# A change to a kernel

A Trainium2 kernel in Tile for eight cores. Each change is traced through the code before it is run; then its result is given, and at the end why.

## The inputs

From the reference program:

~~~python
kernel_name = 'mk_flamingo_gated_d1_seqx_r4_3b7e6b'
~~~

The reference program's inputs, by name, type and shape, before any split over the cores:

~~~text
x: bfloat16 [32, 112, 256]
ctx_1024: bfloat16 [32, 375, 256]
g_xattn: bfloat16 [1]
g_ffn: bfloat16 [1]
L0_xattn_Wq: bfloat16 [256, 256]
L0_xattn_bq: bfloat16 [256]
L0_xattn_Wk: bfloat16 [256, 256]
L0_xattn_bk: bfloat16 [256]
L0_xattn_Wv: bfloat16 [256, 256]
L0_xattn_bv: bfloat16 [256]
L0_xattn_Wo: bfloat16 [256, 256]
L0_xattn_bo: bfloat16 [256]
L0_ffn_w_router: bfloat16 [8, 256]
L0_ffn_w1: bfloat16 [8, 256, 352]
L0_ffn_w2: bfloat16 [8, 352, 256]
L0_ffn_w3: bfloat16 [8, 256, 352]
~~~

## The kernel

This version passes the check below.

~~~python
from concourse import bass, mybir
from concourse.kernels.custom_comms.operand import get_peer_info
from concourse.libnrt import PhysicalAddress, logical_to_physical_core_id
from concourse.bass_primitives import MemoryType
F32 = mybir.dt.float32
BF = mybir.dt.bfloat16
F16 = mybir.dt.float16
I32 = mybir.dt.int32
AF = mybir.ActivationFunctionType
OP = mybir.AluOpType
ET = mybir.EngineType
NB, T, D, KT, KP = 4, 112, 256, 3, 125
E, H = 8, 352
NC = E * H // 128
LAG = 3
def input_shard_spec():
    c = ("core_a", "core_b", "hbm")
    return {"x": (c, None, None), "ctx_1024": (c, None, None)}
def kernel(tc, ins, outs):
    nc = tc.nc
    x, ctx, out = ins["x"], ins["ctx_1024"], outs[0]
    p = "L0_xattn_"
    with (
        tc.sbuf_pool(name="const", bufs=1) as cst,
        tc.sbuf_pool(name="big", bufs=1) as big,
        tc.sbuf_pool(name="work", bufs=2) as wk,
        tc.sbuf_pool(name="small", bufs=4) as sw,
        tc.sbuf_pool(name="hidden", bufs=LAG + 2) as hp,
        tc.sbuf_pool(name="fallback", bufs=1) as fb,
        tc.tile_pool(name="dram", bufs=1, space=MemoryType.DRAM) as dr,
        tc.psum_pool(name="psS", bufs=2) as psS,
        tc.psum_pool(name="psO", bufs=1) as psO,
        tc.psum_pool(name="psM", bufs=3) as psM,
        tc.manual_schedule(engines={ET.PE, ET.Activation, ET.DVE, ET.Pool, ET.SP}),
    ):
        x_sb = big.tile([T, NB, D], BF, name="x_sb")
        ctx_sb = [big.tile([KP, KT, D], BF, name=f"ctx_sb{b}") for b in range(NB)]
        W = {n: cst.tile([128, 2, D], BF, name=n) for n in ("Wk", "Wq", "Wv", "Wo")}
        rows = cst.tile([1, 3, D], BF, name="rows")
        grow = cst.tile([1, 2], BF, name="grow")
        wr_sb = cst.tile([E, D], BF, name="wr_sb")
        w1 = cst.tile([128, 2, E * H], BF, name="w1")
        w3 = cst.tile([128, 2, E * H], BF, name="w3")
        w2 = cst.tile([128, NC, D], BF, name="w2")
        def load_w(q, n):
            q.dma_start(out=W[n][:], in_=ins[p + n].rearrange("(k p) c -> p k c", p=128))
        def load_ctx(q, b):
            q.dma_start(out=ctx_sb[b][:], in_=ctx[b].rearrange("(p k) d -> p k d", k=KT))
        def load_row(q, dst, n):
            q.dma_start(out=dst, in_=ins[n].rearrange("(o c) -> o c", o=1))
        load_ctx(nc.sync, 0)
        nc.scalar.dma_start(out=x_sb[:, 0], in_=x[0])
        load_w(nc.sync, "Wk")
        load_row(nc.scalar, rows[:, 0], p + "bq")
        load_w(nc.scalar, "Wq")
        load_w(nc.sync, "Wv")
        nc.sync.dma_start(out=x_sb[:, 1:], in_=x[1:].rearrange("b t d -> t b d"))
        load_ctx(nc.sync, 1)
        load_row(nc.sync, grow[:, 0:1], "g_xattn")
        load_row(nc.sync, grow[:, 1:2], "g_ffn")
        load_row(nc.sync, rows[:, 1], p + "bv")
        load_row(nc.sync, rows[:, 2], p + "bo")
        load_w(nc.sync, "Wo")
        nc.sync.dma_start(out=wr_sb[:], in_=ins["L0_ffn_w_router"][:, :])
        load_ctx(nc.sync, 2)
        load_ctx(nc.sync, 3)
        for e0 in range(0, E, 2):
            es = slice(e0, e0 + 2)
            for w, n in ((w1, "L0_ffn_w1"), (w3, "L0_ffn_w3")):
                for k in range(2):
                    nc.sync.dma_start(out=w[:, k, e0 * H:(e0 + 2) * H].rearrange("p (e h) -> p e h", e=2),
                                      in_=ins[n][es, k * 128:(k + 1) * 128].rearrange("e p h -> p e h"))
            if e0 % 4 == 0:
                c0 = e0 // 4 * (NC // 2)
                nc.sync.dma_start(out=w2[:, c0:c0 + NC // 2],
                                  in_=ins["L0_ffn_w2"][e0:e0 + 4].rearrange("e h d -> (e h) d").rearrange("(c p) d -> p c d", p=128))
        idb = cst.tile([128, 128], BF, name="idb")
        nc.gpsimd.memset(idb[:], 0.0)
        nc.gpsimd.affine_select(out=idb[:], in_=idb[:], compare_op=OP.not_equal, fill=1.0, base=0,
                                pattern=[[-1, 128]], channel_multiplier=1)
        pi = cst.tile([128, 1], I32, name="pi")
        nc.gpsimd.iota(pi[:], pattern=[[0, 1]], base=0, channel_multiplier=1)
        onesb = cst.tile([1, 128], BF, name="onesb")
        nc.vector.memset(onesb[:], 1.0)
        onesh = cst.tile([1, T], F16, name="onesh")
        nc.vector.memset(onesh[:], 1.0)
        mhalf = cst.tile([T, NB], F32, name="mhalf")
        nc.vector.memset(mhalf[:], -0.5)
        zb = cst.tile([128, 128], BF, name="zb")
        nc.vector.memset(zb[:], 0.0)
        ebase = cst.tile([T, E], F32, name="ebase")
        nc.vector.memset(ebase[:], 2.718281828459045)
        warm = cst.tile([T, 2], F32, name="warm")
        nc.scalar.activation(warm[:], mhalf[:, :2], AF.Exp)
        ctxT = big.tile([128, 2, NB, KT, 128], BF, name="ctxT")
        nc.vector.memset(ctxT[:, :, :, :, KP:], 0.0)
        idh = cst.tile([128, 128], F16, name="idh")
        nc.vector.tensor_copy(idh[:], idb[:])
        nc.vector.tensor_scalar(pi[:], pi[:], 4, 7, OP.arith_shift_right, OP.bitwise_and)
        msk = cst.tile([128, 8], F32, name="msk")
        for v in range(8):
            nc.vector.tensor_scalar(msk[:, v:v + 1], pi[:], float(v), 0.25, OP.is_equal, OP.mult)
        mk8 = cst.tile([128, 8, T], F16, name="mk8")
        nc.vector.tensor_copy(mk8[:], msk[:].unsqueeze(2).broadcast_to([128, 8, T]))
        kT = big.tile([128, 2, NB, KT, 128], BF, name="kT")
        V = big.tile([128, NB, KT, 16, 17], BF, name="V")
        qm = big.tile([128, NB, 2, 8, T], F16, name="qm")
        P = [[big.tile([128, 16 * T + 16], BF, name=f"P{i}{k}") for k in range(KT)] for i in range(2)]
        ssum = big.tile([T, NB, 16], F32, name="ssum")
        bad = cst.tile([1, 1], I32, name="bad")
        onesc = cst.tile([T, 128], BF, name="onesc")
        nc.gpsimd.memset(onesc[:], 1.0)
        xfb = big.tile([T, NB, D], F16, name="xfb")
        gT = big.tile([E, NB, T], BF, name="gT")
        GB = big.tile([128, NB, E, T], BF, name="GB")
        gD = [dr.tile([E, T], BF, name=f"gD{b}") for b in range(NB)]
        xb = big.tile([T, NB, D], F32, name="xb")
        x1 = big.tile([T, NB, D], F32, name="x1")
        xfT = big.tile([128, 2, NB, T], F16, name="xfT")
        wrT = cst.tile([128, 2, E], BF, name="wrT")
        mine = [big.tile([T, D], BF, name=f"mine{b}") for b in range(NB)]
        cols = cst.tile([128, 2], F32, name="cols")
        tg = cst.tile([128, 2], F32, name="tg")
        live = {}
        def ln_stats(src, tag):
            st = wk.tile([T, 6], F32, name="st" + tag)
            mv = wk.tile([T, 2], F32, name="mv" + tag)
            nc.vector.bn_stats(st[:], src)
            nc.vector.bn_aggr(mv[:], st[:])
            rs = wk.tile([T, 1], F32, name="rs" + tag)
            nc.gpsimd.tensor_scalar(rs[:], mv[:, 1:2], 1e-5, None, OP.add)
            nc.gpsimd.tensor_tensor(rs[:], rs[:], mhalf[:, :1], OP.pow)
            return mv, rs
        def ln_apply(eng, dst, src, mv, rs):
            eng.tensor_scalar(dst, src, mv[:, 0:1], rs[:, 0:1], OP.subtract, OP.mult)
        def q_ln(b):
            live["ln1", b] = ln_stats(x_sb[:, b], "a")
        def q_apply(b):
            mv, rs = live["ln1", b]
            xn = wk.tile([T, D], F16, name="xn")
            ln_apply(nc.vector, xn[:], x_sb[:, b], mv, rs)
            live["xn", b] = xn
        def q_tr(b):
            xp = psM.tile([128, 2, T], F16, name="m")
            for k in range(2):
                nc.tensor.transpose(xp[:, k], live["xn", b][:, k * 128:(k + 1) * 128], idh[:T, :T])
            xnT = wk.tile([128, 2, T], F16, name="xnT")
            nc.vector.tensor_copy(xnT[:], xp[:])
            live["xnT", b] = xnT
        def q_proj(b, gs, act=False):
            qp = psM.tile([128, 2, T], F32, name="m")
            q = wk.tile([128, 2, T], F16, name="q")
            for g in gs:
                for k in range(2):
                    nc.tensor.matmul(qp[:, g], lhsT=W["Wq"][:, k, g * 128:(g + 1) * 128], rhs=live["xnT", b][:, k],
                                     start=k == 0 and g == gs[0], stop=k == 1, skip_group_check=True)
            for g in gs:
                if act:
                    nc.scalar.activation(q[:, g], qp[:, g], AF.Identity, bias=cols[:, g:g + 1])
                else:
                    nc.vector.tensor_scalar(q[:, g], qp[:, g], cols[:, g:g + 1], None, OP.add)
            for g in gs:
                (nc.gpsimd if b and g else nc.vector).tensor_tensor(qm[:, b, g], q[:, g].unsqueeze(1).broadcast_to([128, 8, T]), mk8[:], OP.mult)
        def ctx_tr(b, k, act=False):
            cp = psM.tile([128, KT, 128], BF, name="m")
            for t in range(KT):
                nc.tensor.transpose(cp[:, t, :KP], ctx_sb[b][:, t, k * 128:(k + 1) * 128], idb[:KP, :KP])
            if act:
                nc.scalar.activation(ctxT[:, k, b, :, :KP], cp[:, :, :KP], AF.Copy)
            else:
                nc.vector.tensor_copy(ctxT[:, k, b, :, :KP], cp[:, :, :KP])
        def k_proj(b, g, act=False):
            kp = psM.tile([128, KT, 128], F32, name="m")
            for k in range(2):
                nc.tensor.matmul(kp[:], lhsT=W["Wk"][:, k, g * 128:(g + 1) * 128], rhs=ctxT[:, k, b], start=k == 0, stop=k == 1)
            if act:
                nc.scalar.activation(kT[:, g, b], kp[:], AF.Copy)
            else:
                nc.vector.tensor_copy(kT[:, g, b], kp[:])
        def v_proj(b, t):
            vp = psM.tile([128, 16, 16], F32, name="m")
            for k in range(2):
                nc.tensor.matmul(vp[:], lhsT=ctxT[:, k, b, t], rhs=W["Wv"][:, k], start=k == 0, stop=k == 1)
            nc.scalar.activation(V[:, b, t, :, :16], vp[:], AF.Copy)
        def scores(b, t, g):
            s = psS.tile([128, 2, 512], F32, name="s")
            for r in range(2):
                nc.tensor.matmul(s[:, r, :4 * T], lhsT=kT[:, g, b, t], rhs=qm[:, b, g, r * 4:r * 4 + 4], start=True, stop=True)
            nc.scalar.activation(
                P[b % 2][t][:, g * 8 * T:(g + 1) * 8 * T].rearrange("p (r c) -> p r c", r=2),
                s[:, :, :4 * T], AF.Exp)
        def av(b, t):
            if t == 0:
                live["o", b] = psO.tile([128, 16, 17], F32, name="o")
            o = live["o", b]
            for h in range(16):
                nc.tensor.matmul(o[:, h], lhsT=P[b % 2][t][:KP, h * T:h * T + 128], rhs=V[:KP, b, t, h],
                                 start=(t == 0 and h == 0), stop=t == KT - 1, skip_group_check=True)
            if t == KT - 1:
                rs = sw.tile([T, 16, 1], F32, name="rs")
                nc.vector.tensor_copy(ssum[:, b], o[:T, :, 16])
                nc.vector.reciprocal(rs[:], ssum[:, b].unsqueeze(2))
                on = wk.tile([T, 16, 16], F16, name="on")
                nc.vector.tensor_tensor(on[:], o[:T, :, :16], rs[:].broadcast_to([T, 16, 16]), OP.mult)
                live["on", b] = on
        def o_tr(b):
            onf = live["on", b][:].rearrange("p h d -> p (h d)")
            op = psM.tile([128, 2, T], F16, name="m")
            for k in range(2):
                nc.tensor.transpose(op[:, k], onf[:, k * 128:(k + 1) * 128], idh[:T, :T])
            oT = wk.tile([128, 2, T], F16, name="oT")
            if b == NB - 1:
                nc.scalar.activation(oT[:], op[:], AF.Copy)
            else:
                nc.vector.tensor_copy(oT[:], op[:])
            live["oT", b] = oT
        def o_proj(b):
            oT = live["oT", b]
            ap = psM.tile([T, D], F32, name="m")
            for k in range(2):
                nc.tensor.matmul(ap[:], lhsT=oT[:, k], rhs=W["Wo"][:, k], start=k == 0, stop=k == 1)
            nc.vector.scalar_tensor_tensor(x1[:, b], ap[:], tg[:T, 0:1], xb[:, b], OP.mult, OP.add)
            live["ln2", b] = ln_stats(x1[:, b], "b")
        def xf_apply(b):
            ln_apply(nc.vector, xfb[:, b], x1[:, b], *live["ln2", b])
        def xf_tr(b):
            fp = psM.tile([128, 2, T], F16, name="m")
            for k in range(2):
                nc.tensor.transpose(fp[:, k], xfb[:, b, k * 128:(k + 1) * 128], idh[:T, :T])
            if b > 1:
                nc.scalar.activation(xfT[:, :, b], fp[:], AF.Copy)
            else:
                nc.vector.tensor_copy(xfT[:, :, b], fp[:])
        def router(b):
            lp = psM.tile([T, E], F32, name="m")
            for k in range(2):
                nc.tensor.matmul(lp[:], lhsT=xfT[:, k, b], rhs=wrT[:, k], start=k == 0, stop=k == 1)
            l = sw.tile([T, E], F32, name="l")
            nc.vector.tensor_copy(l[:], lp[:])
            m8 = sw.tile([T, 8], F32, name="m8")
            nc.vector.max(m8[:], l[:])
            ex = sw.tile([T, E], F32, name="ex")
            nc.vector.tensor_scalar(ex[:], l[:], m8[:, 0:1], None, OP.subtract)
            sm = sw.tile([T, 1], F32, name="sm")
            live["r", b] = l, m8, ex, sm
        def soft(b):
            _, _, ex, sm = live["r", b]
            if b < 2:
                nc.scalar.activation(ex[:], ex[:], AF.Exp, accum_out=sm[:])
            else:
                nc.gpsimd.tensor_tensor(ex[:], ebase[:], ex[:], OP.pow)
        def gates(b):
            l, m8, ex, sm = live["r", b]
            if b > 1:
                nc.vector.reduce_sum(sm[:], ex[:], axis=mybir.AxisListType.X)
            nc.vector.reciprocal(sm[:], sm[:])
            nc.vector.scalar_tensor_tensor(ex[:], l[:], m8[:, 1:2], ex[:], OP.is_ge, OP.mult)
            g = sw.tile([T, E], BF, name="g")
            nc.vector.tensor_scalar(g[:], ex[:], sm[:], tg[:T, 1:2], OP.mult, OP.mult)
            live["g", b] = g
        def spread(b):
            gp = psM.tile([E, T], BF, name="m")
            nc.tensor.transpose(gp[:], live["g", b][:], idb[:T, :T])
            nc.vector.tensor_copy(gT[:, b], gp[:])
            nc.sync.dma_start(out=gD[b][:], in_=gT[:, b])
            nc.sync.dma_start(out=GB[:, b], in_=gD[b][:].unsqueeze(0).broadcast_to([128, E, T]))
        def check_sums(b0, b1):
            n = (b1 - b0) * 16
            src = ssum[:, b0:b1].rearrange("p b h -> p (b h)")
            cl = sw.tile([T, n], F32, name=f"cl{b0}")
            nc.vector.tensor_scalar(cl[:], src, 1e25, 1e-15, OP.min, OP.max)
            nc.vector.tensor_tensor(live["off"][:, b0 * 16:b1 * 16], cl[:], src, OP.not_equal)
        def check_count():
            cp = psM.tile([1, NB * 16], F32, name="m")
            nc.tensor.matmul(cp[:], lhsT=onesc[:, :1], rhs=live["off"][:], start=True, stop=True)
            nc.vector.reduce_max(bad[:], cp[:], axis=mybir.AxisListType.X)
        def check_load():
            live["bad"] = nc.values_load(bad[:], min_val=0, max_val=128)
        def exact_attention():
            on = live["on", NB - 1]
            onf = on[:].rearrange("p h d -> p (h d)")
            with tc.For_i(0, NB, 1) as b:
                with tc.For_i(0, 2, 1) as g:
                    kc = fb.tile([128, 1, 1, KT, KP], BF, name="kc")
                    nc.vector.tensor_copy(kc[:], kT[:, bass.ds(g, 1), bass.ds(b, 1), :, :KP])
                    with tc.For_i(0, 8, 1) as v:
                        qc = fb.tile([128, 1, 1, 1, T], F16, name="qc")
                        nc.vector.tensor_copy(qc[:], qm[:, bass.ds(b, 1), bass.ds(g, 1), bass.ds(v, 1)])
                        h = g * 8 + v
                        vh = fb.tile([KP, 1, KT, 1, 17], BF, name="vh")
                        nc.vector.tensor_copy(vh[:], V[:KP, bass.ds(b, 1), :, bass.ds(h, 1)])
                        sp = psM.tile([T, KT, KP], F32, name="m")
                        nc.tensor.matmul(sp[:], lhsT=qc[:, 0, 0, 0], rhs=kc[:, 0, 0], start=True, stop=True)
                        mx = fb.tile([T, 1], F32, name="mx")
                        nc.vector.reduce_max(mx[:], sp[:].rearrange("p k c -> p (k c)"), axis=mybir.AxisListType.X)
                        nc.vector.tensor_scalar(mx[:], mx[:], -1.0, None, OP.mult)
                        pe = fb.tile([T, KT, KP], BF, name="pe")
                        nc.scalar.activation(pe[:], sp[:], AF.Exp, bias=mx[:])
                        tp = psM.tile([KP, KT, 128], BF, name="m")
                        for t in range(KT):
                            nc.tensor.transpose(tp[:, t, :T], pe[:, t], idb[:T, :T])
                        pT = fb.tile([KP, KT, T], BF, name="pT")
                        nc.vector.tensor_copy(pT[:], tp[:, :, :T])
                        op = psM.tile([T, 17], F32, name="m")
                        for t in range(KT):
                            nc.tensor.matmul(op[:], lhsT=pT[:, t], rhs=vh[:, 0, t, 0], start=t == 0, stop=t == KT - 1)
                        rc = fb.tile([T, 1], F32, name="rc")
                        nc.vector.reciprocal(rc[:], op[:, 16:17])
                        nc.vector.tensor_scalar(on[:, bass.ds(h, 1)], op[:, :16].unsqueeze(1), rc[:], None, OP.mult)
                op = psM.tile([128, 2, T], F16, name="m")
                for k in range(2):
                    nc.tensor.transpose(op[:, k], onf[:, k * 128:(k + 1) * 128], idh[:T, :T])
                oT = fb.tile([128, 2, T], F16, name="oT")
                nc.vector.tensor_copy(oT[:], op[:])
                ap = psM.tile([T, D], F32, name="m")
                for k in range(2):
                    nc.tensor.matmul(ap[:], lhsT=oT[:, k], rhs=W["Wo"][:, k], start=k == 0, stop=k == 1)
                xr = fb.tile([T, 1, D], F32, name="xr")
                nc.vector.scalar_tensor_tensor(xr[:, 0], ap[:], tg[:T, 0:1], xb[:, bass.ds(b, 1)][:, 0], OP.mult, OP.add)
                nc.vector.tensor_copy(x1[:, bass.ds(b, 1)], xr[:])
                st = fb.tile([T, 6], F32, name="st")
                mv = fb.tile([T, 2], F32, name="mv")
                nc.vector.bn_stats(st[:], xr[:, 0])
                nc.vector.bn_aggr(mv[:], st[:])
                rs = fb.tile([T, 1], F32, name="rs")
                nc.gpsimd.tensor_scalar(rs[:], mv[:, 1:2], 1e-5, None, OP.add)
                nc.gpsimd.tensor_tensor(rs[:], rs[:], mhalf[:, :1], OP.pow)
                xf = fb.tile([T, 1, D], F16, name="xf")
                ln_apply(nc.vector, xf[:, 0], xr[:, 0], mv, rs)
                nc.vector.tensor_copy(xfb[:, bass.ds(b, 1)], xf[:])
                fp = psM.tile([128, 2, T], F16, name="m")
                for k in range(2):
                    nc.tensor.transpose(fp[:, k], xf[:, 0, k * 128:(k + 1) * 128], idh[:T, :T])
                fT = fb.tile([128, 2, 1, T], F16, name="fT")
                nc.vector.tensor_copy(fT[:, :, 0], fp[:])
                nc.vector.tensor_copy(xfT[:, :, bass.ds(b, 1)], fT[:])
                lp = psM.tile([T, E], F32, name="m")
                for k in range(2):
                    nc.tensor.matmul(lp[:], lhsT=fT[:, k, 0], rhs=wrT[:, k], start=k == 0, stop=k == 1)
                l = fb.tile([T, E], F32, name="l")
                nc.vector.tensor_copy(l[:], lp[:])
                m8 = fb.tile([T, 8], F32, name="m8")
                nc.vector.max(m8[:], l[:])
                ex = fb.tile([T, E], F32, name="ex")
                nc.vector.tensor_scalar(ex[:], l[:], m8[:, 0:1], None, OP.subtract)
                nc.gpsimd.tensor_tensor(ex[:], ebase[:], ex[:], OP.pow)
                sm = fb.tile([T, 1], F32, name="sm")
                nc.vector.reduce_sum(sm[:], ex[:], axis=mybir.AxisListType.X)
                nc.vector.reciprocal(sm[:], sm[:])
                nc.vector.scalar_tensor_tensor(ex[:], l[:], m8[:, 1:2], ex[:], OP.is_ge, OP.mult)
                ge = fb.tile([T, E], F32, name="ge")
                nc.vector.tensor_scalar(ge[:], ex[:], sm[:], tg[:T, 1:2], OP.mult, OP.mult)
                gd = fb.tile([T, E, T], BF, name="gd")
                nc.vector.tensor_tensor(gd[:], idb[:T, :T].unsqueeze(1).broadcast_to([T, E, T]),
                                        ge[:].unsqueeze(2).broadcast_to([T, E, T]), OP.mult)
                for i in range(2):
                    gp = psM.tile([128, 1, E // 2, T], F32, name="m")
                    nc.tensor.matmul(gp[:, 0], lhsT=onesc[:], rhs=gd[:, i * 4:i * 4 + 4], start=True, stop=True)
                    nc.vector.tensor_copy(GB[:, bass.ds(b, 1), i * 4:i * 4 + 4], gp[:])
        wp = psS.tile([128, 2, 512], F32, name="s")
        for i in range(24):
            nc.tensor.matmul(wp[:, 0, :128], lhsT=zb[:], rhs=zb[:], start=True, stop=True)
        q_ln(0)
        for i in range(2):
            for k in range(KT):
                nc.gpsimd.memset(P[i][k][:, 16 * T:], 0.0)
        nc.gpsimd.memset(V[:, :, :, :, 16:17], 1.0)
        ctx_tr(0, 0)
        ctx_tr(0, 1, act=True)
        q_apply(0)
        cp = psO.tile([128, 2], F32, name="o")
        for i in range(2):
            nc.tensor.matmul(cp[:, i:i + 1], lhsT=rows[:, 0, i * 128:(i + 1) * 128], rhs=onesb[:, :1],
                             start=i == 0, stop=True, skip_group_check=True)
        nc.vector.tensor_copy(cols[:], cp[:])
        q_tr(0)
        k_proj(0, 0, act=True)
        q_proj(0, (0,), act=True)
        k_proj(0, 1, act=True)
        q_proj(0, (1,), act=False)
        def once(i):
            if i == 4:
                gp = psM.tile([128, 2], F32, name="m")
                nc.tensor.matmul(gp[:], lhsT=onesb[:], rhs=grow[:], start=True, stop=True)
                nc.scalar.activation(tg[:], gp[:], AF.Tanh)
            elif i == 5:
                bvc = psM.tile([128, 2], F32, name="m")
                for k in range(2):
                    nc.tensor.matmul(bvc[:, k:k + 1], lhsT=rows[:, 1, k * 128:(k + 1) * 128], rhs=onesb[:, :1],
                                     start=k == 0, stop=True, skip_group_check=True)
                bvs = cst.tile([128, 2], BF, name="bvs")
                nc.vector.tensor_copy(bvs[:], bvc[:])
                live["bvs"] = bvs
            elif i == 6:
                bvs = live["bvs"]
                bp = psM.tile([1, D], F32, name="m")
                for k in range(2):
                    nc.tensor.matmul(bp[:], lhsT=bvs[:, k:k + 1], rhs=W["Wo"][:, k], start=k == 0, stop=k == 1)
                brow = cst.tile([1, D], F16, name="brow")
                nc.vector.tensor_tensor(brow[:], bp[:], rows[:, 2], OP.add)
                live["brow"] = brow
            elif i == 7:
                bb = psM.tile([T, D], F32, name="m")
                nc.tensor.matmul(bb[:], lhsT=onesh[:], rhs=live["brow"][:], start=True, stop=True)
                bbs = cst.tile([T, D], F32, name="bbs")
                nc.vector.tensor_scalar(bbs[:], bb[:], tg[:T, 0:1], None, OP.mult)
                live["bbs"] = bbs
            elif i == 8:
                wrp = psM.tile([128, 2, E], BF, name="m")
                for k in range(2):
                    nc.tensor.transpose(wrp[:, k], wr_sb[:, k * 128:(k + 1) * 128], idb[:E, :E])
                nc.vector.tensor_copy(wrT[:], wrp[:])
            if i in (8, 9, 14, 20):
                b = (8, 9, 14, 20).index(i)
                nc.gpsimd.tensor_tensor(xb[:, b], live["bbs"][:], x_sb[:, b], OP.add)
        def slot(b, j):
            nxt, prev, old = b + 1 < NB, b > 0, b > 1
            n, q, r = b + 1, b - 1, b - 2
            table = {
                0: [(nxt, lambda: q_ln(n)), (nxt, lambda: ctx_tr(n, 0))],
                1: [(nxt, lambda: q_apply(n)), (nxt, lambda: ctx_tr(n, 1)), (old, lambda: xf_tr(r))],
                2: [(nxt, lambda: q_tr(n)), (nxt, lambda: k_proj(n, 0)), (old, lambda: router(r)), (prev, lambda: o_tr(q))],
                3: [(nxt, lambda: q_proj(n, (0, 1))), (old, lambda: soft(r))],
                4: [(prev, lambda: o_proj(q)), (nxt, lambda: k_proj(n, 1)), (old, lambda: gates(r))],
                5: [(prev, lambda: xf_apply(q)), (old, lambda: spread(r))],
            }
            return [f for on, f in table[j] if on]
        for b in range(NB):
            for j in range(6):
                scores(b, j // 2, j % 2)
                if j < 3:
                    v_proj(b, j)
                if j in (1, 3, 5) and (b or j > 1):
                    av(*((b - 1, 2) if j == 1 else (b, j // 2 - 1)))
                for f in slot(b, j):
                    f()
                once(6 * b + j)
        def up(ps, w, c, rhs, start):
            for k in range(2):
                nc.tensor.matmul(ps, lhsT=w[:, k, c * 128:(c + 1) * 128], rhs=rhs[:, k], start=start and k == 0, stop=k == 1, skip_group_check=True)
        def pair_mm(c, bs, s):
            n = len(bs) * T
            rhs = xfT[:, :, bs[0]:bs[0] + len(bs)]
            for i, ps in enumerate(s):
                up(ps[:, :n], w1, c + i, rhs, True)
                up(ps[:, n:2 * n], w3, c + i, rhs, False)
        def banks():
            s = psS.tile([128, 2, 512], F32, name="s")
            return s, [s[:, 0], s[:, 1]]
        def pair_act(s):
            n = 2 * T
            sl = sw.tile([128, 2, n], BF, name="sla")
            h3 = sw.tile([128, 2, n], BF, name="h3")
            hs = hp.tile([128, 2, n], BF, name="hsa")
            nc.scalar.activation(sl[:], s[:, :, :n], AF.Silu)
            nc.scalar.activation(h3[:], s[:, :, n:2 * n], AF.Copy)
            nc.vector.tensor_tensor(hs[:], h3[:], sl[:], OP.mult)
            return hs
        def single(c, b):
            s = psS.tile([128, 2, 512], F32, name="s")
            for i, w in enumerate((w1, w3)):
                for m in range(3):
                    up(s[:, i, m * T:(m + 1) * T], w, c + m, xfT[:, :, b], m == 0)
            sl = sw.tile([128, 3 * T], BF, name="slb")
            h3 = sw.tile([128, 3 * T], BF, name="h3b")
            hs = hp.tile([128, 3, T], BF, name="hsb")
            nc.scalar.activation(sl[:], s[:, 0, :3 * T], AF.Silu)
            nc.scalar.activation(h3[:], s[:, 1, :3 * T], AF.Copy)
            nc.vector.tensor_tensor(hs[:].rearrange("p m t -> p (m t)"), h3[:], sl[:], OP.mult)
            return hs
        def owners(c):
            got = []
            for q in range(4):
                e = (c * 128 + q * 32) // H
                if got and got[-1][2] == e and got[-1][0] in (0, 64):
                    got[-1][1] = q * 32 + 32
                else:
                    got.append([q * 32, q * 32 + 32, e])
            return got
        def gating(job, hs):
            c, bs = job
            b0, nb = (bs, 1) if isinstance(bs, int) else (bs[0], len(bs))
            width = 3 if nb == 1 else 2
            todo = {}
            for i in range(width):
                for lo, hi, e in owners(c + i):
                    todo.setdefault((lo, hi), []).append((i, e))
            if width == 2 and len(todo) > 1:
                todo = {}
                cuts = sorted({v for i in range(2) for lo, hi, _ in owners(c + i) for v in (lo, hi)})
                for lo, hi in zip(cuts, cuts[1:]):
                    todo[lo, hi] = [(i, ((c + i) * 128 + lo) // H) for i in range(2)]
            for (lo, hi), parts in todo.items():
                while parts:
                    i, e = parts[0]
                    m = 1
                    while m < len(parts) and parts[m] == (i + m, e):
                        m += 1
                    pr = slice(lo, hi)
                    dst = hs[pr, i:i + m].rearrange("p m (b t) -> p m b t", b=nb)
                    g = GB[pr, b0:b0 + nb, e].unsqueeze(1).broadcast_to([hi - lo, m, nb, T])
                    nc.vector.tensor_tensor(dst, dst, g, OP.mult)
                    parts = parts[m:]
        def down(y, c, lhs, first, last):
            nc.tensor.matmul(y, lhsT=lhs, rhs=w2[:, c], start=first, stop=last, skip_group_check=True)
        jobs = [(c, [0, 1]) for c in range(0, NC, 2)] + [(c, [2, 3]) for c in range(0, NC - 6, 2)]
        jobs += [(c, b) for b in (2, 3) for c in (NC - 6, NC - 3)]
        done = []
        y = {}
        def flush(j):
            c, bs = jobs[j]
            hs = done[j]
            if j == 0:
                yy = psO.tile([T, 2, D], F32, name="o")
                y[0], y[1] = yy[:, 0], yy[:, 1]
            elif c == 0:
                y[2], y[3] = [psM.tile([T, D], F32, name="m")[:] for _ in range(2)]
            if isinstance(bs, int):
                for i in range(3):
                    down(y[bs], c + i, hs[:, i], False, c + i == NC - 1)
            else:
                for i in range(2):
                    for k, b in enumerate(bs):
                        down(y[b], c + i, hs[:, i, k * T:(k + 1) * T], c + i == 0 and b != 1, c + i == NC - 1)
            if c + (3 if isinstance(bs, int) else 2) == NC:
                for b in ([bs] if isinstance(bs, int) else bs):
                    nc.vector.tensor_tensor(mine[b][:], y[b], x1[:, b], OP.add)
        def pair_again(j):
            for i in range(2):
                s = psM.tile([128, 512], F32, name="m")
                pair_mm(jobs[j][0] + i, jobs[j][1], [s])
                sl = fb.tile([128, 2 * T], BF, name="sla")
                nc.scalar.activation(sl[:], s[:, :2 * T], AF.Silu)
                nc.vector.tensor_tensor(done[j][:, i], s[:, 2 * T:4 * T], sl[:], OP.mult)
        off = sw.tile([T, NB * 16], BF, name="off")
        live["off"] = off
        check_sums(0, 3)
        av(3, 2)
        check_sums(3, 4)
        tail = {0: [check_count], 1: [check_load], 3: [lambda: xf_tr(2), lambda: o_tr(3)],
                4: [lambda: router(2), lambda: soft(2), lambda: o_proj(3)], 5: [lambda: xf_apply(3)], 6: [lambda: gates(2), lambda: xf_tr(3)],
                7: [lambda: router(3), lambda: soft(3)], 8: [lambda: spread(2)], 9: [lambda: gates(3)], 10: [lambda: spread(3)]}
        for i, (a, bs) in enumerate(jobs):
            if isinstance(bs, int):
                gating(jobs[i - 2], done[i - 2])
                done.append(single(a, bs))
            else:
                s, halves = banks()
                pair_mm(a, bs, halves)
                if i == LAG:
                    with tc.If(live["bad"] != 0, preferred_fallthrough_block=False):
                        exact_attention()
                        for k in range(LAG):
                            pair_again(k)
                            if k < LAG - 2:
                                gating(jobs[k], done[k])
                        pair_mm(a, bs, halves)
                if i > 1:
                    gating(jobs[i - 2], done[i - 2])
                done.append(pair_act(s))
            for f in tail.get(i, ()):
                f()
            if i >= LAG:
                flush(i - LAG)
        n = len(jobs)
        gating(jobs[n - 2], done[n - 2])
        flush(n - 3)
        gating(jobs[n - 1], done[n - 1])
        flush(n - 2)
        flush(n - 1)
        every = [big.tile([T, 8, D], BF, name=f"every{b}") for b in range(NB)]
        o = out.rearrange("(r b) t d -> b t r d", r=8)
        with tc.collective(replica_groups=[list(range(8))], shared_outs=[t[:] for t in every], sems=NB) as cc:
            for arm in tc.SwitchCoreId([ET.Pool, ET.SP]):
                rank = arm.logical % 8
                base = arm.logical - rank
                def address(r):
                    return PhysicalAddress.from_phys(logical_to_physical_core_id(base + r, arm.node_id_4), arm.pa.node_id)
                if rank:
                    peer = get_peer_info(arm.pa, address(0))
                    for b in range(NB):
                        cc.remote_dma(every[b][:, rank], mine[b][:], remote_sem=cc.sems[b], pid=peer.peer_pid,
                                      routing_id=peer.peer_routing_id, dma_engine_mask=peer.peer_dma_mask)
                else:
                    cc.wait_entry_barrier(synchronizes=[t[:] for t in every])
                    total = sum(bin(get_peer_info(address(r), arm.pa).peer_dma_mask).count("1") for r in range(1, 8))
                    for b in range(NB):
                        cc.wait_inc(cc.sems[b], total, acquire=[every[b][:]])
                        nc.sync.dma_start(out=o[b, :, 0], in_=mine[b][:])
                        nc.sync.dma_start(out=o[b, :, 1:], in_=every[b][:, 1:])
~~~

## The check

Each version is built for the chip and then run in the instruction-level simulator with its race detector on. The run must end, and the outputs must be finite and agree with the reference within bounds. A version can fail by a data race, a semaphore race, a deadlock, NaN or inf, wrong values, a read of memory that it has not written, or a refusal by the build. The simulator fills memory that was never written with NaN and refuses most reads of bytes that still belong to an earlier tile. Tile gives a tile its slot at its first write; tiles of one tag take their slots in the order in which the code first writes them, while other ready work may be reordered; a deadlock over slots is found when the kernel is built.

## Change 1, to the kernel above

~~~diff
--- before.py
+++ after.py
@@ -13,6 +13,13 @@
 E, H = 8, 352
 NC = E * H // 128
 LAG = 3
+PLAN = """
+O4 LN1 CT11* S000 O5 LN2 V00 S001 CT10 XN1 V01* S010 V02* LN3 KP10* S011 XN2 QT1 KP11 S020 QP1 CT31 A00 S021
+QM10 O6 QM11* A01 QT2 S100 CT20 QP2 A02 CT21 S101 V12* V11 ON0 S110 KP21 QM21* QM20* O7 CT30 S111 KP20 S120
+XB0 V10* XB1 XB2 OT0 S121 XN3 O8 A10 V31* QT3 OP0 S200 A11 S201 QP3 A12 V20 S210 ON1 KP30 XA0* QM30* S211
+QM31* OT1 KP31 S220 XT0 OP1 S221 V22* V21* S300 RO0 A20 SO0 S301 XA1* A21 GA0 V30* S310 XT1 A22 ON2 XB3 S311
+RO1 SO1 V32* S320 A30 GA1 S321 SP0 A31 SP1 OT2* CK0 J0 A32 ON3 J1 CK1 J2 CC OP2 XA2
+"""
 def input_shard_spec():
     c = ("core_a", "core_b", "hbm")
     return {"x": (c, None, None), "ctx_1024": (c, None, None)}
@@ -23,7 +30,7 @@
     with (
         tc.sbuf_pool(name="const", bufs=1) as cst,
         tc.sbuf_pool(name="big", bufs=1) as big,
-        tc.sbuf_pool(name="work", bufs=2) as wk,
+        tc.sbuf_pool(name="work", bufs=NB) as wk,
         tc.sbuf_pool(name="small", bufs=4) as sw,
         tc.sbuf_pool(name="hidden", bufs=LAG + 2) as hp,
         tc.sbuf_pool(name="fallback", bufs=1) as fb,
@@ -140,16 +147,24 @@
             xn = wk.tile([T, D], F16, name="xn")
             ln_apply(nc.vector, xn[:], x_sb[:, b], mv, rs)
             live["xn", b] = xn
-        def q_tr(b):
+        def copy(dst, src, act):
+            if act:
+                nc.scalar.activation(dst, src, AF.Copy)
+            else:
+                nc.vector.tensor_copy(dst, src)
+        def q_tr(b, act=False):
             xp = psM.tile([128, 2, T], F16, name="m")
             for k in range(2):
                 nc.tensor.transpose(xp[:, k], live["xn", b][:, k * 128:(k + 1) * 128], idh[:T, :T])
             xnT = wk.tile([128, 2, T], F16, name="xnT")
-            nc.vector.tensor_copy(xnT[:], xp[:])
+            copy(xnT[:], xp[:], act)
             live["xnT", b] = xnT
+        def q_mask(b, g, eng):
+            eng.tensor_tensor(qm[:, b, g], live["q", b][:, g].unsqueeze(1).broadcast_to([128, 8, T]), mk8[:], OP.mult)
         def q_proj(b, gs, act=False):
             qp = psM.tile([128, 2, T], F32, name="m")
             q = wk.tile([128, 2, T], F16, name="q")
+            live["q", b] = q
             for g in gs:
                 for k in range(2):
                     nc.tensor.matmul(qp[:, g], lhsT=W["Wq"][:, k, g * 128:(g + 1) * 128], rhs=live["xnT", b][:, k],
@@ -159,29 +174,24 @@
                     nc.scalar.activation(q[:, g], qp[:, g], AF.Identity, bias=cols[:, g:g + 1])
                 else:
                     nc.vector.tensor_scalar(q[:, g], qp[:, g], cols[:, g:g + 1], None, OP.add)
-            for g in gs:
-                (nc.gpsimd if b and g else nc.vector).tensor_tensor(qm[:, b, g], q[:, g].unsqueeze(1).broadcast_to([128, 8, T]), mk8[:], OP.mult)
+            if b == 0:
+                for g in gs:
+                    q_mask(b, g, nc.vector)
         def ctx_tr(b, k, act=False):
             cp = psM.tile([128, KT, 128], BF, name="m")
             for t in range(KT):
                 nc.tensor.transpose(cp[:, t, :KP], ctx_sb[b][:, t, k * 128:(k + 1) * 128], idb[:KP, :KP])
-            if act:
-                nc.scalar.activation(ctxT[:, k, b, :, :KP], cp[:, :, :KP], AF.Copy)
-            else:
-                nc.vector.tensor_copy(ctxT[:, k, b, :, :KP], cp[:, :, :KP])
+            copy(ctxT[:, k, b, :, :KP], cp[:, :, :KP], act)
         def k_proj(b, g, act=False):
             kp = psM.tile([128, KT, 128], F32, name="m")
             for k in range(2):
                 nc.tensor.matmul(kp[:], lhsT=W["Wk"][:, k, g * 128:(g + 1) * 128], rhs=ctxT[:, k, b], start=k == 0, stop=k == 1)
-            if act:
-                nc.scalar.activation(kT[:, g, b], kp[:], AF.Copy)
-            else:
-                nc.vector.tensor_copy(kT[:, g, b], kp[:])
-        def v_proj(b, t):
+            copy(kT[:, g, b], kp[:], act)
+        def v_proj(b, t, act=True):
             vp = psM.tile([128, 16, 16], F32, name="m")
             for k in range(2):
                 nc.tensor.matmul(vp[:], lhsT=ctxT[:, k, b, t], rhs=W["Wv"][:, k], start=k == 0, stop=k == 1)
-            nc.scalar.activation(V[:, b, t, :, :16], vp[:], AF.Copy)
+            copy(V[:, b, t, :, :16], vp[:], act)
         def scores(b, t, g):
             s = psS.tile([128, 2, 512], F32, name="s")
             for r in range(2):
@@ -196,23 +206,21 @@
             for h in range(16):
                 nc.tensor.matmul(o[:, h], lhsT=P[b % 2][t][:KP, h * T:h * T + 128], rhs=V[:KP, b, t, h],
                                  start=(t == 0 and h == 0), stop=t == KT - 1, skip_group_check=True)
-            if t == KT - 1:
-                rs = sw.tile([T, 16, 1], F32, name="rs")
-                nc.vector.tensor_copy(ssum[:, b], o[:T, :, 16])
-                nc.vector.reciprocal(rs[:], ssum[:, b].unsqueeze(2))
-                on = wk.tile([T, 16, 16], F16, name="on")
-                nc.vector.tensor_tensor(on[:], o[:T, :, :16], rs[:].broadcast_to([T, 16, 16]), OP.mult)
-                live["on", b] = on
-        def o_tr(b):
+        def normalize(b):
+            o = live["o", b]
+            rs = sw.tile([T, 16, 1], F32, name="rs")
+            nc.vector.tensor_copy(ssum[:, b], o[:T, :, 16])
+            nc.vector.reciprocal(rs[:], ssum[:, b].unsqueeze(2))
+            on = wk.tile([T, 16, 16], F16, name="on")
+            nc.vector.tensor_tensor(on[:], o[:T, :, :16], rs[:].broadcast_to([T, 16, 16]), OP.mult)
+            live["on", b] = on
+        def o_tr(b, act=False):
             onf = live["on", b][:].rearrange("p h d -> p (h d)")
             op = psM.tile([128, 2, T], F16, name="m")
             for k in range(2):
                 nc.tensor.transpose(op[:, k], onf[:, k * 128:(k + 1) * 128], idh[:T, :T])
             oT = wk.tile([128, 2, T], F16, name="oT")
-            if b == NB - 1:
-                nc.scalar.activation(oT[:], op[:], AF.Copy)
-            else:
-                nc.vector.tensor_copy(oT[:], op[:])
+            copy(oT[:], op[:], act)
             live["oT", b] = oT
         def o_proj(b):
             oT = live["oT", b]
@@ -221,16 +229,13 @@
                 nc.tensor.matmul(ap[:], lhsT=oT[:, k], rhs=W["Wo"][:, k], start=k == 0, stop=k == 1)
             nc.vector.scalar_tensor_tensor(x1[:, b], ap[:], tg[:T, 0:1], xb[:, b], OP.mult, OP.add)
             live["ln2", b] = ln_stats(x1[:, b], "b")
-        def xf_apply(b):
-            ln_apply(nc.vector, xfb[:, b], x1[:, b], *live["ln2", b])
-        def xf_tr(b):
+        def xf_apply(b, eng):
+            ln_apply(eng, xfb[:, b], x1[:, b], *live["ln2", b])
+        def xf_tr(b, act=False):
             fp = psM.tile([128, 2, T], F16, name="m")
             for k in range(2):
                 nc.tensor.transpose(fp[:, k], xfb[:, b, k * 128:(k + 1) * 128], idh[:T, :T])
-            if b > 1:
-                nc.scalar.activation(xfT[:, :, b], fp[:], AF.Copy)
-            else:
-                nc.vector.tensor_copy(xfT[:, :, b], fp[:])
+            copy(xfT[:, :, b], fp[:], act)
         def router(b):
             lp = psM.tile([T, E], F32, name="m")
             for k in range(2):
@@ -410,31 +415,6 @@
                 for k in range(2):
                     nc.tensor.transpose(wrp[:, k], wr_sb[:, k * 128:(k + 1) * 128], idb[:E, :E])
                 nc.vector.tensor_copy(wrT[:], wrp[:])
-            if i in (8, 9, 14, 20):
-                b = (8, 9, 14, 20).index(i)
-                nc.gpsimd.tensor_tensor(xb[:, b], live["bbs"][:], x_sb[:, b], OP.add)
-        def slot(b, j):
-            nxt, prev, old = b + 1 < NB, b > 0, b > 1
-            n, q, r = b + 1, b - 1, b - 2
-            table = {
-                0: [(nxt, lambda: q_ln(n)), (nxt, lambda: ctx_tr(n, 0))],
-                1: [(nxt, lambda: q_apply(n)), (nxt, lambda: ctx_tr(n, 1)), (old, lambda: xf_tr(r))],
-                2: [(nxt, lambda: q_tr(n)), (nxt, lambda: k_proj(n, 0)), (old, lambda: router(r)), (prev, lambda: o_tr(q))],
-                3: [(nxt, lambda: q_proj(n, (0, 1))), (old, lambda: soft(r))],
-                4: [(prev, lambda: o_proj(q)), (nxt, lambda: k_proj(n, 1)), (old, lambda: gates(r))],
-                5: [(prev, lambda: xf_apply(q)), (old, lambda: spread(r))],
-            }
-            return [f for on, f in table[j] if on]
-        for b in range(NB):
-            for j in range(6):
-                scores(b, j // 2, j % 2)
-                if j < 3:
-                    v_proj(b, j)
-                if j in (1, 3, 5) and (b or j > 1):
-                    av(*((b - 1, 2) if j == 1 else (b, j // 2 - 1)))
-                for f in slot(b, j):
-                    f()
-                once(6 * b + j)
         def up(ps, w, c, rhs, start):
             for k in range(2):
                 nc.tensor.matmul(ps, lhsT=w[:, k, c * 128:(c + 1) * 128], rhs=rhs[:, k], start=start and k == 0, stop=k == 1, skip_group_check=True)
@@ -532,15 +512,11 @@
                 sl = fb.tile([128, 2 * T], BF, name="sla")
                 nc.scalar.activation(sl[:], s[:, :2 * T], AF.Silu)
                 nc.vector.tensor_tensor(done[j][:, i], s[:, 2 * T:4 * T], sl[:], OP.mult)
-        off = sw.tile([T, NB * 16], BF, name="off")
-        live["off"] = off
-        check_sums(0, 3)
-        av(3, 2)
-        check_sums(3, 4)
-        tail = {0: [check_count], 1: [check_load], 3: [lambda: xf_tr(2), lambda: o_tr(3)],
-                4: [lambda: router(2), lambda: soft(2), lambda: o_proj(3)], 5: [lambda: xf_apply(3)], 6: [lambda: gates(2), lambda: xf_tr(3)],
+        tail = {1: [check_load], 3: [lambda: xf_tr(2, True), lambda: o_tr(3, True)],
+                4: [lambda: router(2), lambda: soft(2), lambda: o_proj(3)], 5: [lambda: xf_apply(3, nc.vector)], 6: [lambda: gates(2), lambda: xf_tr(3, True)],
                 7: [lambda: router(3), lambda: soft(3)], 8: [lambda: spread(2)], 9: [lambda: gates(3)], 10: [lambda: spread(3)]}
-        for i, (a, bs) in enumerate(jobs):
+        def job(i):
+            a, bs = jobs[i]
             if isinstance(bs, int):
                 gating(jobs[i - 2], done[i - 2])
                 done.append(single(a, bs))
@@ -562,6 +538,39 @@
                 f()
             if i >= LAG:
                 flush(i - LAG)
+        live["off"] = sw.tile([T, NB * 16], BF, name="off")
+        pool, vec = nc.gpsimd, nc.vector
+        step = {
+            "S": lambda a, v: scores(*a),
+            "V": lambda a, v: v_proj(*a, act=not v),
+            "A": lambda a, v: av(*a),
+            "ON": lambda a, v: normalize(*a),
+            "CT": lambda a, v: ctx_tr(*a, act=v),
+            "LN": lambda a, v: q_ln(*a),
+            "XN": lambda a, v: q_apply(*a),
+            "QT": lambda a, v: q_tr(*a, act=v),
+            "QP": lambda a, v: q_proj(*a, (0, 1)),
+            "QM": lambda a, v: q_mask(*a, pool if v else vec),
+            "KP": lambda a, v: k_proj(*a, act=v),
+            "OT": lambda a, v: o_tr(*a, act=v),
+            "OP": lambda a, v: o_proj(*a),
+            "XB": lambda a, v: pool.tensor_tensor(xb[:, a[0]], live["bbs"][:], x_sb[:, a[0]], OP.add),
+            "XA": lambda a, v: xf_apply(*a, vec if v else pool),
+            "XT": lambda a, v: xf_tr(*a, act=v),
+            "RO": lambda a, v: router(*a),
+            "SO": lambda a, v: soft(*a),
+            "GA": lambda a, v: gates(*a),
+            "SP": lambda a, v: spread(*a),
+            "O": lambda a, v: once(*a),
+            "CK": lambda a, v: check_sums(*((0, 3) if a[0] == 0 else (3, 4))),
+            "CC": lambda a, v: check_count(),
+            "J": lambda a, v: job(*a),
+        }
+        for word in PLAN.split():
+            name = word.rstrip("*").rstrip("0123456789")
+            step[name]([int(d) for d in word[len(name):].rstrip("*")], word.endswith("*"))
+        for i in range(LAG, len(jobs)):
+            job(i)
         n = len(jobs)
         gating(jobs[n - 2], done[n - 2])
         flush(n - 3)
~~~

### Trace

1. The diff, hunk by hunk.
 - `PLAN`: a string of step words that replaces the `slot` table as issue order.
 - `work` pool: `bufs=2` to `bufs=NB` (4); tags `xn`, `xnT`, `q`, `on`, `oT`, `st*`, `mv*`, `rs*`.
 - `copy` helper, `q_mask`, `live["q", b]`: copies pick ScalarE or VectorE; masks of `qm` become their own step for b > 0.
 - `ctx_tr`, `k_proj`, `v_proj`: same tiles, engine chosen by flag.
 - `av` loses its tail, now `normalize`: psO tag `o`, `ssum`, `on`.
 - `o_tr`, `xf_apply`, `xf_tr`: engine flags.
 - `once` loses the `xb` lines, now the `XB` step; `slot` and its loop go.
 - `off` allocation moves; `check_sums` and `av(3, 2)` become steps.
 - `tail`: entry `0: [check_count]` goes; `1: [check_load]` stays.
 - The jobs loop becomes `job(i)`; `step` maps words to calls; jobs 3 onwards run after the plan.

2. Parsing. `name = word.rstrip("*").rstrip("0123456789")` makes `S000` into `S`, [0,0,0]; `CT11*` into `CT`, [1,1], v true; `CC` into [] and `check_count()`; `J1` into `job(1)`. `O4` to `O8` call `once`. Every name is a key of `step`. Closed.

3. Scores: are their operands written earlier? Image 0 has its kT and qm from the prologue. `S100` needs `KP10*` and `QM10`; both precede, as do `QP1`, `QT1`, `XN1`, `LN1`. `S101` needs `KP11` and `QM11*`: earlier. `S200`/`S201` follow `KP20`, `KP21`, `QM20*`, `QM21*`, and those follow `QP2`. `S300` follows `KP30` and `QM30*`; `S301` follows `KP31` and `QM31*`. Each KP of image b follows both of its CT words (`CT30` and `CT31` before `KP30`; `CT20`, `CT21` before `KP21`). Closed by that order.

4. `av`: P and V. `A00` comes after `S000`, `S001`, `V00`; its reads `h * T:h * T + 128` at h = 15 end at 1808 = 16·112+16, the zeroed tail. `A10` follows `V10*`, `A11` follows `V11`, `A12` follows `V12*`; `A20`, `A21`, `A22` follow `V20`, `V21*`, `V22*`; `A30`, `A31`, `A32` follow `V30*`, `V31*`, `V32*`. Reuse of `P[0][0]` at `S200` follows `A00`, so it is an ordinary tracked WAR. Closed.

5. psO has one slot. Could the next `o` be written before the last is read? The order is `A02 ... ON0 ... A10`, `A12 ... ON1 ... A20`, `A22 ON2 ... A30`, `A32 ON3`; `yy` in `flush(0)` belongs to job 3. Each owner's reader is issued before the next owner's first write, and VectorE can reach it without the later matmul. No slot cycle.

6. psM has three slots; every step's evacuation is issued within the same step, so no slot waits on later code. `y[2]`, `y[3]` hold two slots only from the flush of job 11, after the last tail item (job 10); that flush runs in job 14. Closed.

7. Work-pool lives. `LN3` is issued early and `XN3` much later, with `xn` of four images; four slots per tag hold one tile per image, so none is overwritten. Growth is roughly 2.4 KiB per extra pair of copies, 5 KiB plus padding. The big tiles (w1, w3, w2 33 KiB, P 21 KiB, every 16 KiB, qm 14 KiB and the rest) come to well under the ≈208 KiB that the Trainium skill's SBUF page gives as usable. Closed.

8. Engines and memory for moved operations. `q_mask` and `xf_apply` on `nc.gpsimd` read `q`, `mk8`, `x1`, `mv`, `rs`, all SBUF, and write SBUF. `XB` on Pool reads `bbs` and `x_sb`, SBUF. The Trainium skill's PSUM page bars GpSimd from PSUM, and none of these touches it. `copy` evacuates PSUM on ScalarE or VectorE only. Closed.

9. Residual and router chain. `XB0` follows `O7` (which sets `bbs`); `OP0` follows `OT0` and `XB0`; `XA0*`, `XT0`, `RO0`, `SO0`, `GA0`, `SP0` come in order, with `O8` (wrT) before `RO0`. `OP1` to `SP1` is likewise. `J0` reads xfT of images 0 and 1 after `XT0` and `XT1`. `J2` gates job 0 with GB of 0 and 1 after `SP0`, `SP1`. `OP2`, `XA2` precede job 3's `xf_tr(2, True)`. Closed.

10. The sum check. `CK0` reads `ssum` 0..2 after `ON2`; `CK1` reads image 3 after `ON3`; `CC` follows both, so `off` is full when `check_count` reads it. That leaves `bad`. Question: is `bad` written before it is read? The only writer is `nc.vector.reduce_max(bad[:], cp[:], ...)` in `check_count`. The only reader is `live["bad"] = nc.values_load(bad[:], min_val=0, max_val=128)` in `check_load`. `bad = cst.tile([1, 1], I32, name="bad")` has no memset anywhere.

11. Where does the reader run? `tail = {1: [check_load], 3: ...}` and `job(i)` still has the loop over `tail.get(i, ())` calling `f()`. So the word `J1` runs `check_load`. The last PLAN line reads `CK0 J0 A32 ON3 J1 CK1 J2 CC OP2 XA2`. By hand: `J0` finds no tail entry; `A32`, `ON3`; `J1` does pair_mm, pair_act and then `check_load`; `CK1`; `J2`; only then `CC` writes `bad`. In the old order `check_count` ran in tail 0 and `check_load` in tail 1, so the write came first.

12. Could something put the load after the write? Dependencies follow the traced accesses: a load traced before the write becomes a read with no prior writer, and the later reduce_max is a WAR behind it. The engines named in `manual_schedule` take the code's order. Nothing reorders the load behind `CC`. The `If` in job 3 uses `live["bad"]` from that early load, never reloaded. So the register load takes bytes of `bad` that no instruction has written.

13. How that shows. The tile has no slot by a write yet, and the simulator fills unwritten memory with NaN and tracks it; the load is a read of never-written bytes. A builder complaint at reading an unallocated tile is conceivable, and the printed lines do not settle it. No earlier step gives a race, a slot cycle or an illegal operand.

14. Weighing: one fault, certain on every schedule, is the `J1` load of `bad` ahead of `CC`. It is met before the branch in job 3. The forecast is failure by reading unwritten memory; a build refusal of the same read is the lesser alternative.

Verdict before the run: it reads memory that it has not written, or goes out of bounds (chance of passing: 3 in 100).

### Result

The version read memory that it had not written, or went out of bounds.

~~~text
concourse.bass_interp.WorkerFailure: Worker process crashed during simulation: 1 (exit code 1), 2 (exit code 1), 3 (exit code 1), 4 (exit code 1), 5 (exit code 1), 6 (exit code 1), 7 (exit code 1), 8 (exit code 1)
Worker 1 raised RuntimeError: Attempt to read data for sbuf tensor bad_219 (id: 43) accessed memory that's uninitialized
(The other workers' errors are in this exception's `raised`, and on stderr.)
~~~

## Trying a fix

Steps 10 to 12 found it: `bad_219` in the message is the tile `bad`, which `J1` loads through the kept tail entry before `CC` writes it. All eight workers stop there. A repair must load after `CC` and before job 3; a plan word does that.

~~~diff
--- before.py
+++ after.py
@@ -19,5 +19,5 @@
 XB0 V10* XB1 XB2 OT0 S121 XN3 O8 A10 V31* QT3 OP0 S200 A11 S201 QP3 A12 V20 S210 ON1 KP30 XA0* QM30* S211
 QM31* OT1 KP31 S220 XT0 OP1 S221 V22* V21* S300 RO0 A20 SO0 S301 XA1* A21 GA0 V30* S310 XT1 A22 ON2 XB3 S311
-RO1 SO1 V32* S320 A30 GA1 S321 SP0 A31 SP1 OT2* CK0 J0 A32 ON3 J1 CK1 J2 CC OP2 XA2
+RO1 SO1 V32* S320 A30 GA1 S321 SP0 A31 SP1 OT2* CK0 J0 A32 ON3 J1 CK1 J2 CC OP2 XA2 CL
 """
 def input_shard_spec():
@@ -513,5 +513,5 @@
                 nc.scalar.activation(sl[:], s[:, :2 * T], AF.Silu)
                 nc.vector.tensor_tensor(done[j][:, i], s[:, 2 * T:4 * T], sl[:], OP.mult)
-        tail = {1: [check_load], 3: [lambda: xf_tr(2, True), lambda: o_tr(3, True)],
+        tail = {3: [lambda: xf_tr(2, True), lambda: o_tr(3, True)],
                 4: [lambda: router(2), lambda: soft(2), lambda: o_proj(3)], 5: [lambda: xf_apply(3, nc.vector)], 6: [lambda: gates(2), lambda: xf_tr(3, True)],
                 7: [lambda: router(3), lambda: soft(3)], 8: [lambda: spread(2)], 9: [lambda: gates(3)], 10: [lambda: spread(3)]}
@@ -565,4 +565,5 @@
             "CK": lambda a, v: check_sums(*((0, 3) if a[0] == 0 else (3, 4))),
             "CC": lambda a, v: check_count(),
+            "CL": lambda a, v: check_load(),
             "J": lambda a, v: job(*a),
         }
~~~

`CL` now loads `bad` after the reduction of `CC`, and job 3 finds `live["bad"]` set. The load waits only for instructions issued earlier, so it closes no cycle; it adds no tile. The first run stopped at this load, so a fault in job 3's branch, the later jobs or the collective could still be hidden. Those parts keep their order. Passing is likely. Chance of passing: 90 in 100.

The patched version passed the check.

The run confirms the order: with `CL` behind `CC` the load of `bad` has its writer first and the check passes; the patched version was not run on a chip. The patch cures the fault and keeps the change, but the load no longer sits a job or more before the branch. "All eight workers stop there" says too much: all eight crashed, and only worker 1's printed error names `bad`.

## Why change 1 failed

A read depends on the writes traced before it, so a load traced ahead of its only writer does not wait for that write. Before the change the ascending job loop gave that order: tail entry 0 ran `check_count` and entry 1 ran `check_load`. By the code, a chip would be harmed too: the `If` in job 3 would branch on whatever the four bytes held, and the real count of out-of-range sums would go unused (not run).

The trace in hindsight. The forecast was right, and by the real cause: steps 10 to 12 found it. The result settles step 13's doubt: the build let the read through and the simulator refused it. The pass of the patched version bears out that no second fault in this check lay behind the load.

Step 7 is false in "2.4 KiB per extra pair of copies": one extra copy of the work tags costs that (2440 bytes a partition before padding), and the two extra copies cost the roughly 5 KiB; its total was not summed. Its "four slots per tag hold one tile per image" is also false for `q`: the prologue calls `q_proj` twice for image 0, so that tag has five tiles, and `QP3` reuses a slot after its readers.

To carry over. When calls are moved from a table into a reordered plan while a companion stays keyed to a loop index, find for each value the companion loads the plan word that writes it and check that it comes first.
